# A change to a kernel

A Trainium2 kernel in raw Bass for eight cores. Each change is traced through the code before it is run; then its result is given, and at the end why.

## The inputs

From the reference program:

~~~python
kernel_name = 'mk_sandwich_d1_jaxref_2048_ff61f4'
~~~

The reference program's inputs, by name, type and shape, before any split over the cores:

~~~text
L0_attn_hidden_states: float32 [2, 4096, 2048]
L0_attn_wq: float32 [2048, 2048]
L0_attn_bq: float32 [2048]
L0_attn_wk: float32 [2048, 2048]
L0_attn_bk: float32 [2048]
L0_attn_wv: float32 [2048, 2048]
L0_attn_bv: float32 [2048]
L0_attn_wo: float32 [2048, 2048]
L0_attn_bo: float32 [2048]
L0_ffn_W1: float32 [8192, 2048]
L0_ffn_W2: float32 [2048, 8192]
L0_ffn_W3: float32 [8192, 2048]
~~~

## The kernel

This version passes the check below. Parts that the changes do not touch are left out, as marked.

~~~python
import numpy as np
import ml_dtypes
import contextlib
import concourse.bass as bass
import concourse.mybir as mybir
from concourse.bass_utils import run_bass_kernel_spmd
F32 = mybir.dt.float32
BF16 = mybir.dt.bfloat16
AF = mybir.ActivationFunctionType
ALU = mybir.AluOpType
bfloat16 = ml_dtypes.bfloat16
N_CORES = 8
D = 2048
HF = 8192
NH = 16
DH = 128
SB = 4096
SP = 1024
TAU = SB // 128
EXP_SHIFT = -12.0
EXP_SCALE = float(1.0 / np.sqrt(DH))
EPS = 1e-5
KB = 1024
CHUNKS = ([(n, kind, i) for n in range(3) for kind in "kv" for i in range(4) if (n, kind, i) != (0, "v", 0)]
          + [(3, "v", i) for i in range(4)] + [(3, "qk", 0)])
NC = len(CHUNKS)
DUOS = [(c, i) for c, (n, kind, x) in enumerate(CHUNKS) for i in range(2 if kind == "v" else 1)]
ND = len(DUOS)
FIRST = [min(d for d in range(ND) if DUOS[d][0] == c) for c in range(NC)]
LAST = [max(d for d in range(ND) if DUOS[d][0] == c) for c in range(NC)]
POS = [min(c for c in range(NC) if CHUNKS[c][0] == n) for n in range(4)]
GROUP = [1, 2, 3, 0]
PM, CP, EV = 14, 8, 6
NB = 14
NF = 32
FM = 14
def pair_blocks(w, half):
    n = w.shape[0] // (2 * half)
    t = w.T.reshape(2, 8, 128, n, 2, half).transpose(3, 2, 4, 0, 1, 5)
    return np.ascontiguousarray(t.reshape(n, 128, 32 * half))
# ... lines 41 to 56 left out
def build_program():
    nc = bass.Bass("TRN2", target_bir_lowering=False)
    x_all = nc.dram_tensor("x_all", [SB, D], F32, kind="ExternalInput").ap()
    wqb = nc.dram_tensor("wqb", [8, 128, 4096], F32, kind="ExternalInput").ap()
    wkb = nc.dram_tensor("wkb", [8, 128, 4096], F32, kind="ExternalInput").ap()
    wvb = nc.dram_tensor("wvb", [4, 128, 8192], F32, kind="ExternalInput").ap()
    wob = nc.dram_tensor("wob", [4, 128, 8192], F32, kind="ExternalInput").ap()
    w13 = nc.dram_tensor("w13", [NF, 128, 8192], F32, kind="ExternalInput").ap()
    w2b = nc.dram_tensor("w2b", [16, 128, 8192], F32, kind="ExternalInput").ap()
    bcols = nc.dram_tensor("bcols", [128, 48], F32, kind="ExternalInput").ap()
    brow = nc.dram_tensor("brow", [1, D], F32, kind="ExternalInput").ap()
    consts = nc.dram_tensor("consts", [128, 256], BF16, kind="ExternalInput").ap()
    out = nc.dram_tensor("out", [SP, D], F32, kind="ExternalOutput").ap()
    wk_bf = nc.dram_tensor("wk_bf", [8, 128, 4096], BF16).ap()
    wv_bf = nc.dram_tensor("wv_bf", [4, 128, 8192], BF16).ap()
    wo_bf = nc.dram_tensor("wo_bf", [4, 128, 8192], BF16).ap()
    kd = nc.dram_tensor("kd", [NH, 128, 3072], BF16).ap()
    vd = nc.dram_tensor("vd", [NH, 128, SB], BF16).ap()
    rsd = nc.dram_tensor("rsd", [NH, SP], F32).ap()
    yd = nc.dram_tensor("yd", [SP, D], F32).ap()
    hd = nc.dram_tensor("hd", [64, 128, SP], BF16).ap()
    od = nc.dram_tensor("od", [SP, D], F32).ap()
    sb_const = nc.alloc_sbuf_tensor("sb_const", [128, 8], F32)
# ... lines 80 to 82 left out
    sb_ident = nc.alloc_sbuf_tensor("sb_ident", [128, 128], BF16)
    sb_h128 = nc.alloc_sbuf_tensor("sb_h128", [128, 128], BF16)
    sb_bcol = nc.alloc_sbuf_tensor("sb_bcol", [128, 48], F32)
    sb_ones = nc.alloc_sbuf_tensor("sb_ones", [128, 2], BF16)
    sb_st = nc.alloc_sbuf_tensor("sb_st", [128, 64], F32)
    sb_rc = nc.alloc_sbuf_tensor("sb_rc", [128, 16], F32)
    sb_sh = nc.alloc_sbuf_tensor("sb_sh", [128, 8], F32)
    BASE = 17664
    def at(name, cols, dtype, off):
        return nc.alloc_sbuf_tensor_at(name, [128, cols], dtype, offset=BASE + int(off * KB))
    XB = [at(f"XB{i}", 16 * SP, BF16, 32 * i) for i in range(2)]
    T = at("T", 3 * 4096, BF16, 64)
# ... lines 95 to 100 left out
    attnT = at("attnT", NH * SP, BF16, 0)
# ... lines 102 to 106 left out
    QT = [at(f"QT{i}", SP, BF16, 164 + 2 * i) for i in range(4)]
    K0 = [at(f"K0{i}", SP, BF16, (172, 174, 112, 114)[i]) for i in range(4)]
    VB = [at(f"VB{i}", SB, BF16, 176 + 8 * i) for i in range(2)]
    P = [at(f"P{i}", SP, BF16, 104 + 2 * i) for i in range(4)]
    R = [at(f"R{i}", SP, BF16, 136 + 2 * i) for i in range(7)]
    rinvb = at("rinvb", SP, F32, 198)
    Oun = [at("Oun0", SP, F32, 116), at("Oun1", SP, F32, 202)]
    Wo = at("Wo", 4 * 8192, BF16, 32)
    bo = at("bo", D, F32, 96)
    YB = at("YB", 16 * SP, BF16, 104)
    YT = at("YT", 3 * 4096, BF16, 136)
    ar = [at(f"ar{i}", D, F32, 160 + 8 * i) for i in range(2)]
    xo = at("xo", D, F32, 176)
    yn = at("yn", D, BF16, 184)
    uring = [at(f"uraw{i}", 8192, BF16, 16 * i) for i in range(3)]
    uraw = [at("ufirst", 8192, BF16, 190)] + [uring[f % 3] for f in range(1, NF)]
    uS = [at(f"uS{i}", 6144, BF16, 48 + 12 * i) for i in range(2)]
    us = [[at(f"us{z}{i}", 512, F32, 72 + 6 * z + 2 * i) for i in range(3)] for z in range(2)]
    gt = [at(f"gt{i}", 512, BF16, 84 + i) for i in range(4)]
    hp = [at(f"hp{i}", 512, BF16, 88 + i) for i in range(4)]
    HADDR = [92 + 2 * i for i in range(6)] + [160 + 2 * i for i in range(22)]
# ... lines 128 to 134 left out
    ROWS = (32, 16, 120, 48)
    ob = [at(f"ob{i}", D, F32, a) for i, a in enumerate(ROWS)]
    yb = [at(f"yb{i}", D, F32, a + 8) for i, a in enumerate(ROWS)]
    ps = [nc.alloc_psum_tensor(f"ps{i}", [128, 1024], F32) for i in range(4)]
    def bank(b):
        return ps[b // 2][:, (b % 2) * 512:(b % 2) * 512 + 512]
    WEAVE = ([("P1", (2 * k, 2 * k + 1)) for k in range(4)] + [("P2", (2 * k, 2 * k + 1)) for k in range(4)]
# ... lines 142 to 144 left out
    JOINS = ("P6", "P5", "P3", "P4")
    def weight_part(p, rw, sw, kj, w, off):
        if p in ("P1", "P2", "P4"):
            q = {"P1": 0, "P2": 1, "P4": 3}[p]
            return rw[:, off + q * 8 * w + kj * w:off + q * 8 * w + (kj + 1) * w]
        i = {"P5": 0, "P6": 1, "P7": 2, "P3": 3}[p]
        return sw[:, off + i * 8 * w + kj * w:off + i * 8 * w + (kj + 1) * w]
    def token_part(p, xb, t, kj, c0, n):
        if p in ("P5", "P6", "P4"):
            o = {"P5": 0, "P6": 1, "P4": 2}[p] * 4096 + kj * 512 + c0
            return t[:, o:o + n]
        half, far = {"P1": (0, 0), "P2": (1, 0), "P3": (1, 1), "P7": (0, 1)}[p]
        o = (half * 8 + kj) * SP + far * 512 + c0
        return xb[:, o:o + n]
# ... lines 159 to 183 left out
    BF_TOTAL = bf_count
    NS = len(stores)
# ... lines 186 to 197 left out
    NR = len(reloads)
    reload_at = {z: k for k, (z, kind, i) in enumerate(reloads)}
    hid_ap = {z: (hre[i] if kind == "re" else hslot[pool[i]]) for z, kind, i in reloads} | {(3, s): hslot[place[3, s]] for s in range(16)}
    UNITS = [(ch, g) for ch in range(3) for g in range(4)] + [(3, 1), (3, 2), (3, 0), (3, 3)]
    stack = contextlib.ExitStack()
    def sem(name):
        return stack.enter_context(nc.semaphore(name))
    with stack:
# ... lines 206 to 233 left out
        s_bc = sem("s_bc")
        s_be = sem("s_be")
        s_sc = sem("s_sc")
# ... lines 237 to 241 left out
        s_rc = sem("s_rc")
        s_rst = sem("s_rst")
        s_rb = sem("s_rb")
        s_oe = sem("s_oe")
        s_oa = sem("s_oa")
        s_nrm = sem("s_nrm")
        s_wc = sem("s_wc")
        s_wo = [sem(f"s_wo{i}") for i in range(4)]
        s_bo = sem("s_bo")
        s_xo = sem("s_xo")
        s_om = sem("s_om")
        s_oev = sem("s_oev")
        s_nmr = sem("s_nmr")
        s_y = sem("s_y")
        s_yst = [sem(f"s_yst{i}") for i in range(2)]
        s_yn = sem("s_yn")
        s_ytp = sem("s_ytp")
        s_ytev = sem("s_ytev")
        s_fT = sem("s_fT")
        s_ur = [sem(f"s_ur{i}") for i in range(3)]
        s_uf = sem("s_uf")
# ... lines 263 to 288 left out
        def x_row(m):
            return GROUP[m // 8] * SP + (m % 8) * 128
        def chunk_done(e, c):
            e.wait_ge(s_mm, PM * (LAST[c] + 1))
        def cast_load(c):
            n, kind, i = CHUNKS[c]
            return n == 0 or (n == 1 and kind == "v")
        cast_total = [16 * sum(1 for z in range(c + 1) if z % 2 == c % 2 and (cast_load(z) or CHUNKS[z][1] == "qk")) for c in range(NC)]
        plain_total = [16 * sum(1 for z in range(c + 1) if z % 2 == c % 2 and not cast_load(z)) for c in range(NC)]
        def raw_ready(e, c):
            if cast_total[c]:
                e.wait_ge(s_raw[c % 2], cast_total[c])
            if plain_total[c]:
                e.wait_ge(s_rawp[c % 2], plain_total[c])
        ws_total = [16 * sum(1 for z in range(c + 1) if z % 2 == c % 2 and ((CHUNKS[z][0] == 0 and CHUNKS[z][1] == "k") or (CHUNKS[z][0] == 1 and CHUNKS[z][1] == "v"))) for c in range(NC)]
        def keeps(c):
            n, kind, i = CHUNKS[c]
            return (n == 0 and kind == "k") or (n == 1 and kind == "v")
        def raw_free(e, c):
            if c >= 2:
                chunk_done(e, c - 2)
                if ws_total[c - 2]:
                    e.wait_ge(s_ws[c % 2], ws_total[c - 2])
        def store_done(e, c):
            e.wait_ge(s_st[c % 2], 16 * (c // 2 + 1))
        def up_weights(e, f):
            if f == 0:
                e.wait_ge(s_uf, 16)
            else:
                e.wait_ge(s_ur[f % 3], 16 * ((f + 2) // 3))
        def hst_done(e, k):
            e.wait_ge(s_hst[k % 4], 16 * (k // 4 + 1))
        with nc.Block() as block:
            @block.gpsimd
            def _(e):
                e.dma_start(out=raw[1][:, :], in_=wvb[0]).then_inc(s_rawv, 16)
                for c, (n, kind, i) in enumerate(CHUNKS):
                    if c == 0:
                        e.wait_ge(s_x[5], 16)
                    if c == 1:
# ... lines 329 to 342 left out
                for b in range(2, NB, 2):
# ... lines 344 to 348 left out
                    if b < 10:
                        for z in range(4):
                            e.wait_ge(s_sc, TAU * (b - 1) + 16 * z)
                            e.dma_start(out=wo_bf[b // 2 - 1, :, z * 2048:(z + 1) * 2048],
                                        in_=wob[b // 2 - 1, :, z * 2048:(z + 1) * 2048]).then_inc(s_wc, 16)
                e.wait_ge(s_wc, 16 * 16)
                e.wait_ge(s_pj, 7 * NB)
                e.dma_start(out=bo[:, :], in_=brow[0:1, :].partition_broadcast(128)).then_inc(s_bo, 16)
                for c in range(4):
                    for z in range(4):
                        e.wait_ge(s_sc, TAU * 14 + 4 * (4 * c + z))
                        e.dma_start(out=Wo[:, c * 8192 + z * 2048:c * 8192 + (z + 1) * 2048],
                                    in_=wo_bf[c, :, z * 2048:(z + 1) * 2048]).then_inc(s_wo[c], 16)
                e.wait_ge(s_nrm, NH)
                e.dma_start(out=uraw[0][:, :], in_=w13[0]).then_inc(s_uf, 16)
                for f in range(1, NF):
                    if f == 1:
                        e.wait_ge(s_om, 32)
                    elif f >= 4:
                        e.wait_ge(s_um, FM * (f - 2))
# ... lines 369 to 383 left out
            def _(e):
# ... lines 385 to 387 left out
                def load_x(m):
                    if m >= 6:
                        e.wait_ge(s_xn, max(z for z in range(m) if xbuf[z] == xbuf[m]) + 1)
                    r = x_row(m)
                    e.dma_start(out=xf[xbuf[m]][:, :], in_=x_all[r:r + 128, :]).then_inc(s_x[xbuf[m]], 16)
# ... lines 393 to 441 left out
                def load_k(b):
                    if b == 1:
                        chunk_done(e, NC - 1)
                    else:
                        e.wait_ge(s_pj, 7 * (b - 1))
                    e.dma_start(out=kraw[:, :], in_=wk_bf[b // 2 + 1]).then_inc(s_rk, 16)
                def inverse(h):
                    e.wait_ge(s_rc, h + 1)
                    e.dma_start(out=rsd[h].rearrange("(p s) -> p s", s=8), in_=sb_rc[:, (h % 2) * 8:(h % 2) * 8 + 8]).then_inc(s_rst, 16)
                    e.wait_ge(s_rst, 16 * (h + 1))
                    if h > 0:
                        e.wait_ge(s_nrm, h)
                    e.dma_start(out=rinvb[:, :], in_=rsd[h:h + 1, :].partition_broadcast(128)).then_inc(s_rb, 16)
                load_k(1)
# ... lines 456 to 513 left out
            def _(e):
                def transposes(m, src, s_done, s_free):
                    for jb in range(4):
                        if m > 0:
                            e.wait_ge(s_free, 4 * (m - 1) + jb + 1)
                        for u in range(4):
                            j = 4 * jb + u
                            last = e.matmul(bank(4 + jb)[:, u * 128:(u + 1) * 128], src[:, j * 128:(j + 1) * 128],
                                            sb_ident[:, :], start=(u == 0), stop=(u == 3))
                        last.then_inc(s_done, 1)
                def x_transposes(m):
                    e.wait_ge(s_xn, m + 1)
                    transposes(m, xn[m % 2], s_tp, s_tev)
                e.wait_ge(s_const, 16 * 3)
                def plain_values(m):
                    e.wait_ge(s_tev, 4 * (m + 1))
                    if m >= 4:
                        e.wait_ge(s_vpe, m - 3)
                    w = raw[1].ap().rearrange("p (f j n) -> p j f n", f=2, j=16)
                    for j in range(16):
                        last = e.matmul(bank(m % 4).rearrange("p (f n) -> p f n", f=2),
                                        XB[0][:, j * SP + m * 128:j * SP + (m + 1) * 128], w[:, j], start=(j == 0), stop=(j == 15))
                    last.then_inc(s_vp, 1)
# ... lines 537 to 601 left out
                def scores(m):
                    h, t = divmod(m, TAU)
                    if t == 0:
                        e.wait_ge(s_km[h % 2], 16 * (h // 2 + 1))
                        if h >= 2:
                            b = 2 * (h // 2) - 2
                            e.wait_ge(s_be, 3 * (b + 1))
                            e.wait_ge(s_bc, 4 * (b + 1))
                    if t == 24 and h >= 2:
                        b = 2 * (h // 2) - 1
                        e.wait_ge(s_be, 3 * (b + 1))
                        e.wait_ge(s_bc, 4 * (b + 1))
                    if m >= 2:
                        e.wait_ge(s_exp, m - 1)
                    left = km[h % 2][:, t * 128:(t + 1) * 128] if t < 24 else K0[h % 4][:, (t - 24) * 128:(t - 23) * 128]
                    for hh in range(2):
                        last = e.matmul(ps[m % 2][:, hh * 512:(hh + 1) * 512], left, QT[h % 4][:, hh * 512:(hh + 1) * 512],
                                        start=True, stop=True)
                    last.then_inc(s_sc, 1)
                def woven(b, t):
                    p, steps = WEAVE[t]
                    if steps[0] == 0:
                        if p == "P1":
                            if b % 2 == 0:
                                e.wait_ge(s_rq, 16 * (b // 2 + 1))
                            else:
                                e.wait_ge(s_rk, 16 * (b // 2 + 1))
                            if b > 0:
                                e.wait_ge(s_bc, 4 * b)
                        elif p == "P2":
                            if b > 0:
                                e.wait_ge(s_be, 3 * b)
                        elif p == "P6":
                            e.wait_ge(s_bS, 4 * b + 2)
                            e.wait_ge(s_bc, 4 * b + 1)
                        elif p == "P7":
                            e.wait_ge(s_bS, 4 * b + 3)
                            e.wait_ge(s_be, 3 * b + 1)
                            if b > 0:
                                e.wait_ge(s_rc, b)
                        elif p == "P5":
                            e.wait_ge(s_bc, 4 * b + 2)
                        elif p == "P3":
                            e.wait_ge(s_bS, 4 * b + 4)
                            e.wait_ge(s_bc, 4 * b + 3)
                        else:
                            e.wait_ge(s_be, 3 * b + 2)
                    if b % 2 == 0:
                        rw, sw = qraw[min(b, 1)], qS[min(b, 1)]
                    else:
                        rw, sw = kraw, kS
                    dst = bank(7 if p in ("P2", "P7", "P4") else 6)
                    for kj in steps:
                        last = e.matmul(dst, weight_part(p, rw, sw, kj, 128, 0), token_part(p, XB[1], T, kj, 0, 512),
                                        start=(p in ("P1", "P2", "P7") and kj == 0), stop=(kj == 7),
                                        skip_group_check=p in JOINS)
                    if steps[-1] == 7:
                        last.then_inc(s_pj, 1)
                def row_sums(h):
                    e.wait_ge(s_tree, 14 * (h + 1))
                    if h + 1 < NB:
                        e.wait_ge(s_be, 3 * (h + 1) + 1)
                    else:
                        e.wait_ge(s_be, 3 * NB)
                    if h >= 1:
                        e.wait_ge(s_rc, h)
                    f0 = 2 * (h % 2)
                    for f in range(2):
                        src = R[f0 + f].ap().rearrange("p (q s) -> p s q", s=8)
                        for s in range(8):
                            last = e.matmul(bank(7)[:, s:s + 1], src[:, s, :], sb_ones[:, 0:1],
                                            start=(f == 0 and s == 0), stop=(f == 1 and s == 7))
                    last.then_inc(s_rs, 1)
                def values(m):
                    h, t = divmod(m, TAU)
                    if t == 0:
                        e.wait_ge(s_vb[h % 2], 16 * (h // 2 + 1))
                        if h >= 1:
                            e.wait_ge(s_oe, h)
                            e.wait_ge(s_oa, h)
                    e.wait_ge(s_exp, m + 1)
                    for hh in range(2):
                        last = e.matmul(bank(4 + hh), VB[h % 2][:, t * 128:(t + 1) * 128], P[m % 4][:, hh * 512:(hh + 1) * 512],
                                        start=(t == 0), stop=(t == TAU - 1))
                    last.then_inc(s_pv, 1)
                scores(0)
                for m in range(NH * TAU):
                    h, t = divmod(m, TAU)
                    if m + 1 < NH * TAU:
                        scores(m + 1)
                    if h < NB:
                        woven(h, t)
                    if t == 10 and h >= 1:
                        row_sums(h - 1)
                    if m >= 1:
                        values(m - 1)
                values(NH * TAU - 1)
                def y_transposes(i):
                    e.wait_ge(s_yn, i + 1)
                    transposes(i, yn, s_ytp, s_ytev)
                def output_part(i, c, heads):
                    for k in heads:
                        last = e.matmul(bank(c), attnT[:, k * SP + i * 128:k * SP + (i + 1) * 128],
                                        Wo[:, c * 8192 + k * 512:c * 8192 + (k + 1) * 512], start=(k == 0), stop=(k == NH - 1))
                    return last
                for i in range(8):
                    if i == 0:
                        e.wait_ge(s_nrm, NH - 1)
                        for c in range(4):
                            if c == 2:
                                row_sums(NH - 1)
                            e.wait_ge(s_wo[c], 16 * 4)
                            output_part(0, c, range(NH - 1))
                        e.wait_ge(s_nrm, NH)
                        for c in range(4):
                            output_part(0, c, [NH - 1]).then_inc(s_om, 1)
                        e.wait_ge(s_oe, NH)
                        e.wait_ge(s_oa, NH)
                        e.wait_ge(s_rc, NH)
                    else:
                        for c in range(4):
                            if c == 1 and i >= 2:
                                y_transposes(i - 2)
                            e.wait_ge(s_oev, 4 * (i - 1) + c + 1)
                            output_part(i, c, range(NH)).then_inc(s_om, 1)
                y_transposes(6)
                def up_product(f, p, which, b):
                    sw = uS[f % 2]
                    rw = uraw[f]
                    for kj in range(8):
                        if p in ("P1", "P2", "P4", "P7"):
                            q = {"P1": 0, "P2": 1, "P7": 2, "P4": 3}[p]
                            left = rw[:, which * 4096 + q * 1024 + kj * 128:which * 4096 + q * 1024 + (kj + 1) * 128]
                        else:
                            q = {"P5": 0, "P6": 1, "P3": 2}[p]
                            left = sw[:, which * 3072 + q * 1024 + kj * 128:which * 3072 + q * 1024 + (kj + 1) * 128]
                        last = e.matmul(bank(b), left, token_part(p, YB, YT, kj, 0, 512),
                                        start=(p in ("P1", "P2", "P7") and kj == 0), stop=(kj == 7),
                                            skip_group_check=p in JOINS)
                    last.then_inc(s_um, 1)
                def hadamard(f):
                    for k in range(4):
                        e.wait_ge(s_uh, 4 * f + (1, 3, 4, 2)[k])
                        if f > 0:
                            e.wait_ge(s_he, 4 * (f - 1) + k + 1)
                        e.matmul(bank(4 + k), sb_h128[:, :], hp[k][:, :], start=True, stop=True).then_inc(s_hm, 1)
                for f in range(NF):
# ... lines 749 to 751 left out
                    else:
                        e.wait_ge(s_ytev, 16)
                        e.wait_ge(s_oev, 29)
                    up_product(f, "P1", 0, 0)
                    if f > 0:
                        e.wait_ge(s_uh, 4 * (f - 1) + 3)
                    else:
                        e.wait_ge(s_oev, 31)
                    up_product(f, "P1", 1, 2)
                    for w in range(2):
                        if f > 0:
                            e.wait_ge(s_ua, 6 * (f - 1) + 5 + w)
                        else:
                            e.wait_ge(s_oev, 30 + 2 * w)
                        up_product(f, "P2", w, 2 * w + 1)
                    if f == 0:
# ... lines 768 to 796 left out
                seen = set()
                def term(u, j, q, r, first, last):
                    g = UNITS[u][1]
                    tile = (q, 4 * g + j)
                    if tile not in seen:
                        seen.add(tile)
                        if q == 3:
                            e.wait_ge(s_bf, BF_TOTAL)
                        else:
                            k = reload_at[tile]
                            e.wait_ge(s_hr[k % 4], 16 * (k // 4 + 1))
                    return e.matmul(bank(r), hid_ap[tile][:, r * 128:(r + 1) * 128],
                                    comb[u][:, q * 2048 + j * 512:q * 2048 + (j + 1) * 512], start=first, stop=last)
# ... lines 810 to 851 left out
                def root(m):
                    b = (m % 2) * 32
                    e.wait_ge(s_var, m + 1)
                    e.activation(sb_st[:, b + 26:b + 27], sb_st[:, b + 25:b + 26], AF.Sqrt, bias=EPS).then_inc(s_std, 1)
                def columns(dst, jb, i):
                    return dst.ap().rearrange("p (j t) -> p j t", t=SP)[:, 4 * jb:4 * jb + 4, i * 128:(i + 1) * 128]
                def turned(m, dst, i, s_done, s_free):
                    for jb in range(4):
                        e.wait_ge(s_done, 4 * m + jb + 1)
                        e.copy(columns(dst, jb, i), bank(4 + jb).rearrange("p (j t) -> p j t", t=128)).then_inc(s_free, 1)
                e.wait_ge(s_memset, 4)
                e.wait_ge(s_const, 16 * 3)
                def values_out(m):
                    e.wait_ge(s_vp, m + 1)
                    e.copy(stg[1].ap().rearrange("p (h t k) -> p h t k", h=4, k=128)[:, :, m, :],
                           bank(m % 4).rearrange("p (h k) -> p h k", k=128)).then_inc(s_vpe, 1)
# ... lines 868 to 877 left out
                    def keep(which, j, p, b):
                        e.wait_ge(s_mm, PM * d + p + which + 1)
                        if d > 0:
                            e.wait_ge(s_ev, EV * (d - 1) + (1, 5, 3)[j] + which)
                        e.copy(sc[which][j][:, 0:width], bank(b)[:, 0:width]).then_inc(s_cp, 1)
# ... lines 883 to 955 left out
                def had_out(f):
                    q, p = divmod(f, 8)
                    if f == 0:
                        for z in range(2):
                            e.wait_ge(s_yst[z], 16 * 4)
                    for k in range(4):
                        tile, far = divmod(k, 2)
                        slot, after = made[q, 2 * p + tile]
                        e.wait_ge(s_hm, 4 * f + k + 1)
                        if far == 0 and after is not None:
                            hst_done(e, after)
                        e.copy(hslot[slot][:, far * 512:(far + 1) * 512], bank(4 + k)).then_inc(s_he, 1)
                for f in range(NF):
                    def keep_up(which, j, p, b):
                        e.wait_ge(s_um, FM * f + p + which + 1)
                        if f > 0:
                            if which == 0:
                                e.wait_ge(s_us, 4 * (f - 1) + (1, 4, 2)[j])
                            else:
                                e.wait_ge(s_uh, 4 * (f - 1) + (1, 4, 2)[j])
                        e.copy(us[which][j][:, :], bank(b)).then_inc(s_uc, 1)
                    def silu(k, src):
                        if f > 0:
                            e.wait_ge(s_uh, 4 * (f - 1) + (1, 3, 4, 2)[k])
                        e.activation(gt[k][:, :], src, AF.Silu).then_inc(s_us, 1)
# ... lines 981 to 1016 left out
            def _(e):
                count = [0]
                def ordered(inst):
                    inst.then_inc(s_dve, 1)
                    count[0] += 1
                    e.wait_ge(s_dve, count[0])
                def stats(m, src):
                    b = (m % 2) * 32
                    for i in range(4):
                        last = e.bn_stats(sb_st[:, b + i * 6:b + (i + 1) * 6], src[:, i * 512:(i + 1) * 512])
                    ordered(last)
                    e.bn_aggr(sb_st[:, b + 24:b + 26], sb_st[:, b:b + 24]).then_inc(s_var, 1)
                def inverse(m):
                    b = (m % 2) * 32
                    e.wait_ge(s_std, m + 1)
                    e.wait_ge(s_var, m + 1)
                    ordered(e.reciprocal(sb_st[:, b + 27:b + 28], sb_st[:, b + 26:b + 27]))
                def shift(m):
                    b = (m % 2) * 32
                    return e.tensor_scalar(sb_st[:, b + 28:b + 29], sb_st[:, b + 24:b + 25], sb_st[:, b + 27:b + 28], -1.0, ALU.mult, ALU.mult)
# ... lines 1037 to 1040 left out
                def x_stats(m):
                    e.wait_ge(s_x[xbuf[m]], 16 * (xuse[m] + 1))
                    stats(m, xf[xbuf[m]])
                def x_norm(m):
                    b = (m % 2) * 32
                    inverse(m)
                    if m >= 2:
                        e.wait_ge(s_tp, 4 * (m - 1))
                    e.tensor_scalar(xn[m % 2][:, :], xf[xbuf[m]][:, :], sb_st[:, b + 24:b + 25], sb_st[:, b + 27:b + 28],
                                    ALU.subtract, ALU.mult).then_inc(s_xn, 1)
# ... lines 1051 to 1064 left out
                def token_sums(xb, t, c0, n, s_sum, base):
                    b3 = xb.ap().rearrange("p (j t) -> p j t", t=SP)
                    t3 = t.ap().rearrange("p (q j t) -> p q j t", q=3, t=512)
                    b11, b12 = b3[:, 0:8, c0:c0 + n], b3[:, 0:8, 512 + c0:512 + c0 + n]
                    b21, b22 = b3[:, 8:16, c0:c0 + n], b3[:, 8:16, 512 + c0:512 + c0 + n]
                    t1, t2, t4 = (t3[:, q, :, c0:c0 + n] for q in range(3))
                    e.tensor_tensor(t1, b12, b11, ALU.subtract).then_inc(s_sum, 1)
                    e.wait_ge(s_sum, base + 1)
                    e.tensor_tensor(t2, b22, t1, ALU.subtract).then_inc(s_sum, 1)
                    e.tensor_tensor(b12, b22, b12, ALU.subtract).then_inc(s_sum, 1)
                    e.wait_ge(s_sum, base + 2)
                    e.tensor_tensor(t4, b21, t2, ALU.subtract).then_inc(s_sum, 1)
# ... lines 1077 to 1082 left out
                for d, (c, part) in enumerate(DUOS):
# ... lines 1084 to 1092 left out
                    def total(which, j, p):
# ... lines 1094 to 1097 left out
                        if kind == "v":
                            h0, t = (0, 2 * part + which) if j == 0 else (2, 2 * part + which + (4 if j == 1 else 0))
                            dst = stg[c % 2].ap().rearrange("p (h t k) -> p h t k", h=4, k=128)[:, h0:h0 + 2, t, :]
                            e.tensor_tensor(dst, src.rearrange("p (h k) -> p h k", k=128), kept.rearrange("p (h k) -> p h k", k=128),
                                            ALU.add).then_inc(s_ev, 1)
                            return
                        second, far = (j > 0), (512 if j == 1 else 0)
# ... lines 1105 to 1108 left out
                        else:
                            dst = (QT if which == 0 else K0)[second][:, far:far + 512]
                            bias = sb_bcol[:, 16 * which + second:16 * which + second + 1]
                        e.scalar_tensor_tensor(dst, src, bias, kept, ALU.add, ALU.add).then_inc(s_ev, 1)
                    if c >= 2 and kind != "qk" and d == FIRST[c]:
                        store_done(e, c - 2)
# ... lines 1115 to 1131 left out
                def block_sums(b):
                    if b % 2 == 0:
                        rw, sw = qraw[min(b, 1)], qS[min(b, 1)]
                        e.wait_ge(s_rq, 16 * (b // 2 + 1))
                    else:
                        rw, sw = kraw, kS
                        e.wait_ge(s_rk, 16 * (b // 2 + 1))
                    if b >= 3:
                        e.wait_ge(s_pj, 7 * (b - 1))
                    a, s = rw.ap().rearrange("p (q n) -> p q n", q=4), sw.ap().rearrange("p (q n) -> p q n", q=4)
                    e.tensor_tensor(s[:, 0, :], a[:, 2, :], a[:, 3, :], ALU.add).then_inc(s_bS, 1)
                    e.wait_ge(s_bS, 4 * b + 1)
                    e.tensor_tensor(s[:, 1, :], s[:, 0, :], a[:, 0, :], ALU.subtract).then_inc(s_bS, 1)
                    e.tensor_tensor(s[:, 2, :], a[:, 0, :], a[:, 2, :], ALU.subtract).then_inc(s_bS, 1)
                    e.wait_ge(s_bS, 4 * b + 2)
                    e.tensor_tensor(s[:, 3, :], a[:, 1, :], s[:, 1, :], ALU.subtract).then_inc(s_bS, 1)
                def block_total(b, j):
                    e.wait_ge(s_pj, 7 * b + (2, 5, 7)[j])
                    e.wait_ge(s_bc, 4 * b + (1, 3, 2)[j])
                    hd0 = 2 * (b // 2) + 2 + (j > 0)
                    dst, bc = (QT, 0) if b % 2 == 0 else (K0, 16)
                    far = 512 if j == 1 else 0
                    e.scalar_tensor_tensor(dst[hd0 % 4][:, far:far + 512], bank(7), sb_bcol[:, bc + hd0:bc + hd0 + 1],
                                           sc[0][(0, 2, 1)[j]][:, :], ALU.add, ALU.add).then_inc(s_be, 1)
                def out_half(h):
                    e.wait_ge(s_pv, TAU * (h + 1))
                    if h >= 2:
                        e.wait_ge(s_nrm, h - 1)
                    e.tensor_copy(Oun[h % 2][:, 0:512], bank(4)).then_inc(s_oe, 1)
                def normalise(h):
                    e.wait_ge(s_rb, 16 * (h + 1))
                    e.wait_ge(s_oe, h + 1)
                    e.wait_ge(s_oa, h + 1)
                    ordered(e.tensor_tensor(Oun[h % 2][:, :], Oun[h % 2][:, :], rinvb[:, :], ALU.mult))
                    e.tensor_scalar_add(attnT[:, h * SP:(h + 1) * SP], Oun[h % 2][:, :], sb_bcol[:, 32 + h:33 + h]).then_inc(s_nrm, 1)
                def recip(h):
                    e.wait_ge(s_rs, h + 1)
                    if h >= 2:
                        e.wait_ge(s_rst, 16 * (h - 1))
                    e.reciprocal(sb_rc[:, (h % 2) * 8:(h % 2) * 8 + 8], bank(7)[:, 0:8]).then_inc(s_rc, 1)
                e.wait_ge(s_memset, 4)
                block_sums(0)
                tree = [0]
                for h in range(NH):
                    f0, f1 = R[2 * (h % 2)], R[2 * (h % 2) + 1]
                    ra, rb, rd = R[4], R[5], R[6]
                    def pair(dst, i):
                        m = h * TAU + 2 * i
                        e.wait_ge(s_exp, m + 2)
                        e.wait_ge(s_tree, tree[0])
                        e.tensor_tensor(dst[:, :], P[m % 4][:, :], P[(m + 1) % 4][:, :], ALU.add).then_inc(s_pair, 1)
                    def fold(dst, src):
                        e.wait_ge(s_pair, pairs_done)
                        e.wait_ge(s_tree, tree[0])
                        e.tensor_tensor(dst[:, :], dst[:, :], src[:, :], ALU.add).then_inc(s_tree, 1)
                        tree[0] += 1
                    for i in range(16):
# ... lines 1189 to 1210 left out
                            block_total(h, 0)
                        if i == 4 and h >= 1:
                            recip(h - 1)
                        if i == 8 and h + 1 < NB:
                            block_sums(h + 1)
                        if i == 10 and h < NB:
                            block_total(h, 1)
                        if i == 13 and h >= 1:
                            normalise(h - 1)
                recip(NH - 1)
                normalise(NH - 1)
                def y_quarters(i):
                    c0 = (i - 4) * 128
                    b3 = YB.ap().rearrange("p (j t) -> p j t", t=SP)
                    t3 = YT.ap().rearrange("p (q j t) -> p q j t", q=3, t=512)
                    b11, b12 = b3[:, 0:8, c0:c0 + 128], b3[:, 0:8, 512 + c0:640 + c0]
                    b21, b22 = b3[:, 8:16, c0:c0 + 128], b3[:, 8:16, 512 + c0:640 + c0]
                    return b11, b12, b21, b22, [t3[:, q, :, c0:c0 + 128] for q in range(3)]
                def first_sums(i):
                    e.wait_ge(s_ytev, 4 * (i + 1))
                    b11, b12, b21, b22, t = y_quarters(i)
                    e.tensor_tensor(t[0], b12, b11, ALU.subtract).then_inc(s_fT, 1)
                    e.wait_ge(s_fT, 2 * (i - 4) + 1)
                    e.tensor_tensor(t[1], b22, t[0], ALU.subtract).then_inc(s_fT, 1)
                def last_sums(i):
                    b11, b12, b21, b22, t = y_quarters(i)
                    e.wait_ge(s_fT, 2 * (i - 4) + 2)
                    e.tensor_tensor(b12, b22, b12, ALU.subtract).then_inc(s_fT, 1)
                    e.tensor_tensor(t[2], b21, t[1], ALU.subtract).then_inc(s_fT, 1)
                e.wait_ge(s_bo, 16)
                for i in range(8):
                    n1, n2 = 32 + 2 * i, 33 + 2 * i
                    b = (n1 % 2) * 32
                    a = ar[i % 2]
                    if i >= 2:
                        e.wait_ge(s_yst[i % 2], 16 * (i // 2))
                        e.wait_ge(s_yn, i - 1)
                    for c in range(4):
                        e.wait_ge(s_om, 4 * i + c + 1)
                        e.tensor_tensor(a[:, c * 512:(c + 1) * 512], bank(c), bo[:, c * 512:(c + 1) * 512], ALU.add).then_inc(s_oev, 1)
                        if c >= 1:
                            e.wait_ge(s_oev, 4 * i + c)
                            e.bn_stats(sb_st[:, b + (c - 1) * 6:b + c * 6], a[:, (c - 1) * 512:c * 512])
                    e.wait_ge(s_oev, 4 * i + 4)
                    ordered(e.bn_stats(sb_st[:, b + 18:b + 24], a[:, 1536:2048]))
                    e.bn_aggr(sb_st[:, b + 24:b + 26], sb_st[:, b:b + 24]).then_inc(s_var, 1)
                    inverse(n1)
                    e.wait_ge(s_xo, 16 * (i + 1))
                    e.scalar_tensor_tensor(a[:, :], a[:, :], sb_st[:, b + 27:b + 28], xo[:, :], ALU.mult, ALU.add).then_inc(s_y, 1)
                    e.tensor_scalar(sb_sh[:, i:i + 1], sb_st[:, b + 24:b + 25], sb_st[:, b + 27:b + 28], 1.0, ALU.mult, ALU.mult)
                    e.wait_ge(s_y, i + 1)
# ... lines 1262 to 1266 left out
                def up_parts(f, w):
                    a = uraw[f][:, w * 4096:(w + 1) * 4096].rearrange("p (q n) -> p q n", q=4)
                    s = uS[f % 2][:, w * 3072:(w + 1) * 3072].rearrange("p (q n) -> p q n", q=3)
                    return a, s
                def first_parts(f):
                    if f >= 2:
                        e.wait_ge(s_um, FM * (f - 1))
                    up_weights(e, f)
                    for w in range(2):
                        a, s = up_parts(f, w)
                        e.tensor_tensor(s[:, 0, :], a[:, 2, :], a[:, 3, :], ALU.add).then_inc(s_uS, 1)
                        e.wait_ge(s_uS, 8 * f + 2 * w + 1)
                        e.tensor_tensor(s[:, 1, :], s[:, 0, :], a[:, 0, :], ALU.subtract).then_inc(s_uS, 1)
                def last_parts(f):
                    for w in range(2):
                        a, s = up_parts(f, w)
                        e.wait_ge(s_uS, 8 * f + 2 * w + 2)
                        e.tensor_tensor(a[:, 2, :], a[:, 0, :], a[:, 2, :], ALU.subtract).then_inc(s_uS, 1)
                    e.wait_ge(s_uS, 8 * f + 4)
                    for w in range(2):
                        a, s = up_parts(f, w)
                        e.tensor_tensor(s[:, 2, :], a[:, 1, :], s[:, 1, :], ALU.subtract).then_inc(s_uS, 1)
                bf = [0]
                def butterflies(w):
                    for sa, sb, sp, need, made_by in moves[w]:
                        e.wait_ge(s_he, 4 * made_by + 4)
                        if max(need, bf[0] - 2) > 0:
                            e.wait_ge(s_bf, max(need, bf[0] - 2))
                        a, b, t = hslot[sa][:, :], hslot[sb][:, :], hslot[sp][:, :]
                        e.tensor_tensor(t, a, b, ALU.subtract).then_inc(s_bf, 1)
                        e.tensor_tensor(a, a, b, ALU.add).then_inc(s_bf, 1)
                        bf[0] += 2
                def up_total(f, which, j, p):
                    e.wait_ge(s_um, FM * f + p + which + 1)
                    e.wait_ge(s_uc, 6 * f + (1, 5, 3)[j] + which)
                    kept = us[which][(0, 2, 1)[j]]
                    e.tensor_tensor(kept[:, :], bank(2 * which + 1), kept[:, :], ALU.add).then_inc(s_ua, 1)
                def gated(f, k, s_need, lin):
                    e.wait_ge(s_us, 4 * f + s_need)
                    if f > 0:
                        e.wait_ge(s_hm, 4 * (f - 1) + k + 1)
                    e.tensor_tensor(hp[k][:, :], gt[k][:, :], lin, ALU.mult).then_inc(s_uh, 1)
                def combine(u):
# ... lines 1310 to 1312 left out
                    c = [cm[:, q * 2048:(q + 1) * 2048] for q in range(4)]
                    e.tensor_tensor(c[0], w[0], w[1], ALU.add).then_inc(s_cb, 1)
                    e.tensor_tensor(c[1], w[0], w[1], ALU.subtract).then_inc(s_cb, 1)
                    e.wait_ge(s_cb, 8 * u + 2)
                    e.tensor_tensor(w[0], w[2], w[3], ALU.add).then_inc(s_cb, 1)
                    e.tensor_tensor(w[1], w[2], w[3], ALU.subtract).then_inc(s_cb, 1)
                    e.wait_ge(s_cb, 8 * u + 3)
# ... lines 1320 to 1322 left out
                    e.wait_ge(s_cb, 8 * u + 5)
                    e.tensor_tensor(c[0], c[0], w[0], ALU.add).then_inc(s_cb, 1)
                    e.wait_ge(s_cb, 8 * u + 6)
                    e.tensor_tensor(c[1], c[1], w[1], ALU.add).then_inc(s_cb, 1)
                first_sums(5)
                first_sums(6)
# ... lines 1329 to 1355 left out
                def comb_free(u):
                    v = 12 if u == 15 else u - 2
                    if v in (3, 7, 11):
                        e.wait_ge(s_dm, 8 * (v // 4 + 1))
                    else:
                        e.wait_ge(s_dk, [x for x in range(16) if x % 4 != 3 and x < 14].index(v) + 1)
                def row_stats(k):
                    ch, r = divmod(k, 8)
                    e.wait_ge(s_de, k + 1)
                    e.bn_stats(sb_dst[:, r * 24 + ch * 6:r * 24 + ch * 6 + 6], dstg[k % 4][:, :]).then_inc(s_dbn, 1)
# ... lines 1366 to 1390 left out
def _hadamard(n):
    M = np.array([[1.0]], dtype=np.float64)
    while M.shape[0] < n:
        M = np.block([[M, M], [M, -M]])
    return M
def kernel(L0_attn_hidden_states, L0_attn_wq, L0_attn_bq, L0_attn_wk,
# ... lines 1397 to 1399 left out
    B, S, _ = x.shape
    def f32(a):
        return np.asarray(a, dtype=np.float32)
    def columns(a):
        return f32(a).reshape(NH, 128).T
# ... lines 1405 to 1428 left out
~~~

## The check

Each version is built for the chip and then run in the instruction-level simulator with its race detector on. The run must end, and the outputs must be finite and agree with the reference within bounds. A version can fail by a data race, a semaphore race, a deadlock, NaN or inf, wrong values, a read of memory that it has not written, or a refusal by the build. The simulator fills memory that was never written with NaN and refuses most reads of bytes that still belong to an earlier tile. The race detector takes semaphore waits and drains, with what follows from them, as order. Queue order serves between TensorE's matmuls and transposes, except in the row-tile case below; on another engine it does not order a compute instruction's write after an earlier compute instruction's read, whatever the distance. It also counts as data races, when nothing orders them, two engines on one PSUM bank and 32-partition quadrant, reads included; two matmuls from different row tiles of one tiling mode into one bank and quadrant; and two Pool instructions in which different Q7 cores both read or both write the same 16 partitions, the cores being counted from each operand's start partition. A wait on an engine's compute instruction covers its earlier compute instructions. Most reads of SBUF or PSUM bytes last written under another tensor's name are refused, padding included.

## Change 1, to the kernel above

~~~diff
--- before.py
+++ after.py
@@ -113,6 +113,7 @@
     Oun = [at("Oun0", SP, F32, 116), at("Oun1", SP, F32, 202)]
     Wo = at("Wo", 4 * 8192, BF16, 32)
     bo = at("bo", D, F32, 96)
+    early = [at(f"early{c}", 512, F32, 120 + 2 * c) for c in range(4)]
     YB = at("YB", 16 * SP, BF16, 104)
     YT = at("YT", 3 * 4096, BF16, 136)
     ar = [at(f"ar{i}", D, F32, 160 + 8 * i) for i in range(2)]
@@ -250,6 +251,8 @@
         s_bo = sem("s_bo")
         s_xo = sem("s_xo")
         s_om = sem("s_om")
+        s_pm = sem("s_pm")
+        s_pe = sem("s_pe")
         s_oev = sem("s_oev")
         s_nmr = sem("s_nmr")
         s_y = sem("s_y")
@@ -316,6 +319,10 @@
                 e.wait_ge(s_uf, 16)
             else:
                 e.wait_ge(s_ur[f % 3], 16 * ((f + 2) // 3))
+        BEGIN = 14 * TAU + 10
+        EARLY = (14, 14, 14, 12)
+        def output_bank(i, c):
+            return bank((6, 4, 5, 7)[c] if i == 1 else c)
         def hst_done(e, k):
             e.wait_ge(s_hst[k % 4], 16 * (k // 4 + 1))
         with nc.Block() as block:
@@ -356,7 +363,7 @@
                 e.dma_start(out=bo[:, :], in_=brow[0:1, :].partition_broadcast(128)).then_inc(s_bo, 16)
                 for c in range(4):
                     for z in range(4):
-                        e.wait_ge(s_sc, TAU * 14 + 4 * (4 * c + z))
+                        e.wait_ge(s_sc, TAU * 14 + (z if c == 0 else 3 * (4 * c + z) - 8))
                         e.dma_start(out=Wo[:, c * 8192 + z * 2048:c * 8192 + (z + 1) * 2048],
                                     in_=wo_bf[c, :, z * 2048:(z + 1) * 2048]).then_inc(s_wo[c], 16)
                 e.wait_ge(s_nrm, NH)
@@ -657,7 +664,29 @@
                                         skip_group_check=p in JOINS)
                     if steps[-1] == 7:
                         last.then_inc(s_pj, 1)
+                def early_output(m):
+                    c, k = divmod(m - BEGIN, 14)
+                    if k == 0:
+                        e.wait_ge(s_wo[c], 16 * 4)
+                        if c < 2:
+                            e.wait_ge(s_bc, 4 * NB)
+                            e.wait_ge(s_be, 3 * NB)
+                            e.wait_ge(s_nrm, 14)
+                        else:
+                            e.wait_ge(s_pe, c - 1)
+                        if c == 1:
+                            e.wait_ge(s_rc, 14)
+                        if c == 3:
+                            e.wait_ge(s_rc, 15)
+                    x = e.matmul(bank(6 + c % 2), attnT[:, k * SP:k * SP + 128], Wo[:, c * 8192 + k * 512:c * 8192 + (k + 1) * 512],
+                                 start=(k == 0), stop=(k == EARLY[c] - 1))
+                    if k == EARLY[c] - 1:
+                        x.then_inc(s_pm, 1)
                 def row_sums(h):
+                    if h == 14:
+                        e.wait_ge(s_pe, 2)
+                    if h == 15:
+                        e.wait_ge(s_pe, 4)
                     e.wait_ge(s_tree, 14 * (h + 1))
                     if h + 1 < NB:
                         e.wait_ge(s_be, 3 * (h + 1) + 1)
@@ -691,6 +720,8 @@
                         scores(m + 1)
                     if h < NB:
                         woven(h, t)
+                    elif m >= BEGIN:
+                        early_output(m)
                     if t == 10 and h >= 1:
                         row_sums(h - 1)
                     if m >= 1:
@@ -701,29 +732,33 @@
                     transposes(i, yn, s_ytp, s_ytev)
                 def output_part(i, c, heads):
                     for k in heads:
-                        last = e.matmul(bank(c), attnT[:, k * SP + i * 128:k * SP + (i + 1) * 128],
-                                        Wo[:, c * 8192 + k * 512:c * 8192 + (k + 1) * 512], start=(k == 0), stop=(k == NH - 1))
+                        last = e.matmul(output_bank(i, c), attnT[:, k * SP + i * 128:k * SP + (i + 1) * 128],
+                                        Wo[:, c * 8192 + k * 512:c * 8192 + (k + 1) * 512],
+                                        start=(k == (EARLY[c] if i == 0 else 0)), stop=(k == NH - 1))
                     return last
-                for i in range(8):
-                    if i == 0:
-                        e.wait_ge(s_nrm, NH - 1)
-                        for c in range(4):
-                            if c == 2:
-                                row_sums(NH - 1)
-                            e.wait_ge(s_wo[c], 16 * 4)
-                            output_part(0, c, range(NH - 1))
-                        e.wait_ge(s_nrm, NH)
-                        for c in range(4):
-                            output_part(0, c, [NH - 1]).then_inc(s_om, 1)
-                        e.wait_ge(s_oe, NH)
-                        e.wait_ge(s_oa, NH)
-                        e.wait_ge(s_rc, NH)
-                    else:
-                        for c in range(4):
-                            if c == 1 and i >= 2:
-                                y_transposes(i - 2)
-                            e.wait_ge(s_oev, 4 * (i - 1) + c + 1)
-                            output_part(i, c, range(NH)).then_inc(s_om, 1)
+                e.wait_ge(s_nrm, NH - 1)
+                for c in range(4):
+                    output_part(0, c, range(EARLY[c], NH - 1))
+                e.wait_ge(s_pe, 3)
+                output_part(1, 0, range(NH - 1))
+                e.wait_ge(s_oe, NH)
+                e.wait_ge(s_oa, NH)
+                output_part(1, 1, range(NH - 1))
+                row_sums(NH - 1)
+                output_part(1, 2, range(NH - 1))
+                e.wait_ge(s_rc, NH)
+                output_part(1, 3, range(NH - 1))
+                e.wait_ge(s_nrm, NH)
+                for i in range(2):
+                    for c in range(4):
+                        output_part(i, c, [NH - 1]).then_inc(s_om, 1)
+                for i in range(2, 8):
+                    for c in range(4):
+                        if c == 1:
+                            e.wait_ge(s_oev, 8)
+                            y_transposes(i - 2)
+                        e.wait_ge(s_oev, 4 * (i - 1 if i > 2 else 0) + c + 1)
+                        output_part(i, c, range(NH)).then_inc(s_om, 1)
                 y_transposes(6)
                 def up_product(f, p, which, b):
                     sw = uS[f % 2]
@@ -1171,6 +1206,10 @@
                     e.reciprocal(sb_rc[:, (h % 2) * 8:(h % 2) * 8 + 8], bank(7)[:, 0:8]).then_inc(s_rc, 1)
                 e.wait_ge(s_memset, 4)
                 block_sums(0)
+                def early_out(c):
+                    e.wait_ge(s_bo, 16)
+                    e.wait_ge(s_pm, c + 1)
+                    e.tensor_tensor(early[c][:, :], bank(6 + c % 2), bo[:, c * 512:(c + 1) * 512], ALU.add).then_inc(s_pe, 1)
                 tree = [0]
                 for h in range(NH):
                     f0, f1 = R[2 * (h % 2)], R[2 * (h % 2) + 1]
@@ -1217,6 +1256,11 @@
                             block_total(h, 1)
                         if i == 13 and h >= 1:
                             normalise(h - 1)
+                        if h >= 14:
+                            for c in range(4):
+                                if (BEGIN + 14 * c + EARLY[c] - 14 * TAU) // 2 + 1 == 16 * (h - 14) + i:
+                                    early_out(c)
+                early_out(3)
                 recip(NH - 1)
                 normalise(NH - 1)
                 def y_quarters(i):
@@ -1237,7 +1281,7 @@
                     e.wait_ge(s_fT, 2 * (i - 4) + 2)
                     e.tensor_tensor(b12, b22, b12, ALU.subtract).then_inc(s_fT, 1)
                     e.tensor_tensor(t[2], b21, t[1], ALU.subtract).then_inc(s_fT, 1)
-                e.wait_ge(s_bo, 16)
+                e.wait_ge(s_pe, 4)
                 for i in range(8):
                     n1, n2 = 32 + 2 * i, 33 + 2 * i
                     b = (n1 % 2) * 32
@@ -1247,7 +1291,8 @@
                         e.wait_ge(s_yn, i - 1)
                     for c in range(4):
                         e.wait_ge(s_om, 4 * i + c + 1)
-                        e.tensor_tensor(a[:, c * 512:(c + 1) * 512], bank(c), bo[:, c * 512:(c + 1) * 512], ALU.add).then_inc(s_oev, 1)
+                        bias = early[c][:, :] if i == 0 else bo[:, c * 512:(c + 1) * 512]
+                        e.tensor_tensor(a[:, c * 512:(c + 1) * 512], output_bank(i, c), bias, ALU.add).then_inc(s_oev, 1)
                         if c >= 1:
                             e.wait_ge(s_oev, 4 * i + c)
                             e.bn_stats(sb_st[:, b + (c - 1) * 6:b + c * 6], a[:, (c - 1) * 512:c * 512])
~~~

### Trace

1. Hunks, in order.
- `early`: four F32 [128, 512] tiles at 120, 122, 124 and 126 KB, 2 KB each.
- Semaphores `s_pm` and `s_pe`.
- `BEGIN = 14 * TAU + 10` = 458, `EARLY = (14, 14, 14, 12)`, `output_bank` (row tile 1 goes to banks 6, 4, 5, 7).
- Pool: the `s_sc` thresholds for the `Wo` loads move earlier.
- TensorE: `early_output(m)` into banks 6 and 7, with waits on `s_wo`, `s_bc`, `s_be`, `s_nrm`, `s_pe`, `s_rc`; `row_sums` gains waits on `s_pe`; the main loop calls `early_output` from m = 458.
- TensorE tail: row tiles 0 and 1 are run with 15 heads each, then head 15; tiles 2 to 7 get new `s_oev` waits.
- VectorE: `early_out(c)` writes `early[c]` and increments `s_pe`; it is called from the pair loop and once after it; the later loop waits `s_pe` 4 and reads `early` and `output_bank`.

2. Space and ownership of `early`. It spans 120 to 128 KB. `Oun0` is 4 KB at 116 and ends at 120; `P` covers 104 to 112; the last two `K0` tiles cover 112 to 116; `R` starts at 136. `YB` covers 104 to 136 and therefore overlaps `early`. Some tiles of the weaving are allocated on left-out lines, so earlier tenants cannot all be named. Can a `YB` write hit `early` before it is read? `YB` is written after `y_transposes(0)`, which now follows `e.wait_ge(s_oev, 8)`; the four reads of `early` are increments 1 to 4. That line closes it.

3. Pool thresholds. For c = 0 they are 448, 449, 450, 451. For c = 1, `3 * (4 * c + z) - 8` gives 4, 7, 10, 13, so 452 to 461. For c = 3 the last is 448 + 37 = 485. At iteration m = 458 TensorE has issued `scores(459)`, so `s_sc` can reach 460 without further help, and the four loads of `s_wo[0]` need only 451. The wait `s_wo[0]` 64 is satisfiable. The reuse of the bytes of `XB[1]` and `T` is held by `e.wait_ge(s_pj, 7 * NB)`, which stands before these loads.

4. First trip of `early_output`, m = 458, which is h = 14, t = 10. `divmod(0, 14)` gives c = 0, k = 0. Waits: `s_wo[0]` 64 (step 3), `s_bc` 56 and `s_be` 42 (blocks 0 to 13, all from the weaving of heads 0 to 13, finished by then), and `e.wait_ge(s_nrm, 14)`. Who supplies the 14th increment of `s_nrm`? The increment is in `normalise(h)`: `e.tensor_scalar_add(attnT[...]).then_inc(s_nrm, 1)`, one per head. The 14th is `normalise(13)`.

5. When does `normalise(13)` run? VectorE calls it by `if i == 13 and h >= 1: normalise(h - 1)`, so in h = 14, i = 13. `normalise(12)` in h = 13 leaves `s_nrm` at 13. Its first wait is `e.wait_ge(s_rb, 16 * (h + 1))`, here 224. That comes from `inverse(13)` on the DMA-issuing queue, which begins with `e.wait_ge(s_rc, h + 1)`, that is 14. `s_rc` 14 comes from `recip(13)`, called in h = 14 at i = 4, whose first wait is `e.wait_ge(s_rs, h + 1)`, that is 14. `s_rs` 14 is the last matmul of `row_sums(13)`.

6. Where does `row_sums(13)` stand on TensorE? In the loop body of m = 458:
`elif m >= BEGIN: early_output(m)` comes first, then `if t == 10 and h >= 1: row_sums(h - 1)`. With h = 14 and t = 10 that is `row_sums(13)`, in the same iteration and after `early_output(458)`. The engine's wait on `s_nrm` 14 thus stands in front of the only instruction that leads to it. The Trainium skill says each engine has its own instruction stream with its own program counter, and its page on TensorE lets only LDWEIGHTS be pulled ahead while MATMULs stay in program order. So `row_sums(13)` cannot pass the wait.

7. Could the count of `s_nrm` be larger than assumed, so that 14 is met earlier? Other users test it: `out_half` waits `s_nrm` h - 1 for `Oun` of head h - 2; `inverse(h)` waits h before `rinvb` is reloaded; the tail waits NH - 1 before heads 0 to 14 and NH before head 15. All agree with one increment per head. An extra increment elsewhere would let these waits pass too early in the passing version. The cycle is therefore: TensorE waits for `s_nrm` 14, `normalise(13)` needs `s_rb`, that needs `s_rc` 14, that needs `s_rs` 14, that needs TensorE to go on. No timing changes it.

8. Does the pair loop independently need TensorE? `pair(dst, 13)` for h = 14 waits `s_exp` 448 + 26 + 2 = 476, hence `scores(475)`, issued in iteration 474. So even without `row_sums`, `normalise(13)` lies behind scores that TensorE has not issued at 458. The wait is too early by either route.

9. A later place, were the first not there: `row_sums(14)` at m = 490 has `if h == 14: e.wait_ge(s_pe, 2)`. The second `s_pe` is `early_out(1)`, placed where (458 + 14 + 14 - 448) // 2 + 1 = 20 equals 16 * (h - 14) + i, so h = 15, i = 4. In that iteration `recip(14)` stands before it and waits `s_rs` 15, which is `row_sums(14)`. VectorE would wait in `recip(14)` while TensorE waits for an `early_out` behind it: a second cycle, of the same kind.

10. Middle of `early_output` for bank use. c = 1 starts at m = 472 in bank 7 after `s_rc` 14, so the bank's row sums of head 13 would have been read. c = 2 reuses bank 6 after `s_pe` 1 and c = 3 reuses bank 7 after `s_pe` 2 and `s_rc` 15. c = 3 has k from 0 to 11, m = 500 to 511, which matches the loop's end at 512. These are sound as orders but are never reached.

11. The tail. Tile 0 restarts banks 0 to 3 at head `EARLY[c]`, and `early[c]`, which holds the earlier heads plus `bo`, is added in the evacuation. Tile 1 uses banks 6, 4, 5, 7, guarded by `s_pe` 3, by `s_oe` and `s_oa` NH, and for bank 7 by `s_rc` NH. Tile 2 waits `s_oev` 1 to 4 on banks 0 to 3, and tiles from 3 on wait 4 * (i - 1) + c + 1. The transposes into banks 4 to 7 wait `s_oev` 8, after tile 1 is read out. No first-met fault arises here.

12. Weighing. New VectorE operands are one PSUM input plus one SBUF input, which is legal. The fault met first is the cycle at m = 458, through `e.wait_ge(s_nrm, 14)` placed before `row_sums(13)`. It holds on every schedule, and the cycle of step 9 stands behind it. The forecast is that the run stops with TensorE, VectorE and the DMA-issuing queue waiting on each other.

Verdict before the run: it deadlocks (chance of passing: 3 in 100).

### Result

The version deadlocked.

~~~text
DeadlockException: Deadlock detected!
simulate(): machine quiescent with 5 timeline(s) still parked — deadlock:
  Core 0: DVE waits for PE, PE waits for DVE.
  Core 0: DVE is stuck at I-27997 (EventSemaphore, just before kernel.py:1206): s_rs (Sem146) is 13 and must be >= 14. PE I-11917 (Matmult, kernel.py:701) would add 1, but comes 20 instructions after I-11897, where PE is stuck; 2 more instructions would add to it.
  Core 0: PE is stuck at I-11897 (EventSemaphore, just before kernel.py:681): s_nrm (Sem152) is 13 and must be >= 14. DVE I-28057 (TensorScalarPtr, kernel.py:1201) would add 1, but comes 60 instructions after I-27997, where DVE is stuck; 2 more instructions would add to it.
  Core 0: SP is stuck at I-808 (EventSemaphore, just before kernel.py:457): s_rc (Sem147) is 13 and must be >= 14. DVE I-27999 (Reciprocal, kernel.py:1206) would add 1, but comes 2 instructions after I-27997, where DVE is stuck; 2 more instructions would add to it.
  Core 0: ACT is stuck at I-23074 (EventSemaphore, just before kernel.py:955): s_sc (Sem141) is 460 and must be >= 461. PE I-11923 (Matmult, kernel.py:625) would add 1, but comes 26 instructions after I-11897, where PE is stuck; 51 more instructions would add to it.
  Core 0: PL is stuck at I-316 (EventSemaphore, just before kernel.py:367): s_sc (Sem141) is 460 and must be >= 461. PE I-11923 (Matmult, kernel.py:625) would add 1, but comes 26 instructions after I-11897, where PE is stuck; 51 more instructions would add to it.
~~~

## Trying a fix

Steps 5, 6 and 8 found it: `s_nrm` 13 below 14 is the wait of `early_output` at m = 458; `s_rs` and `s_rc` 13 are steps 5 and 6's links. Step 8 forbids head 13 in all of c = 0; step 9's cycle needs `early_out(1)` before `recip(14)`.

~~~diff
--- before.py
+++ after.py
@@ -321,5 +321,5 @@
                 e.wait_ge(s_ur[f % 3], 16 * ((f + 2) // 3))
         BEGIN = 14 * TAU + 10
-        EARLY = (14, 14, 14, 12)
+        EARLY = (13, 14, 14, 12)
         def output_bank(i, c):
             return bank((6, 4, 5, 7)[c] if i == 1 else c)
@@ -667,4 +667,8 @@
                 def early_output(m):
                     c, k = divmod(m - BEGIN, 14)
+                    if k >= EARLY[c]:
+                        return
+                    if c == 1 and k == 13:
+                        e.wait_ge(s_nrm, 14)
                     if k == 0:
                         e.wait_ge(s_wo[c], 16 * 4)
@@ -672,5 +676,5 @@
                             e.wait_ge(s_bc, 4 * NB)
                             e.wait_ge(s_be, 3 * NB)
-                            e.wait_ge(s_nrm, 14)
+                            e.wait_ge(s_nrm, 13)
                         else:
                             e.wait_ge(s_pe, c - 1)
@@ -1259,5 +1263,5 @@
                         if h >= 14:
                             for c in range(4):
-                                if (BEGIN + 14 * c + EARLY[c] - 14 * TAU) // 2 + 1 == 16 * (h - 14) + i:
+                                if (BEGIN + 14 * c + EARLY[c] - 14 * TAU) // 2 == 16 * (h - 14) + i:
                                     early_out(c)
                 early_out(3)
~~~

`s_nrm` 13 precedes m = 458, and head 13 is first read at m = 485, past the scores its normalisation needs. The `early_out` calls fall in slots 11, 19 and 26, so `s_pe` 2 precedes `recip(14)` in slot 20. The tail starts column 0 at head 13, keeping every sum complete. The remaining risks are left-out tenants of 120 to 128 KB and the order of left-out VectorE steps; both look likely to be safe. Chance of passing: 85 in 100.

The patched version passed the check.

The pass confirms the new order: heads 0 to 12 before `s_nrm` 14, head 13 from m = 485, and `early_out(1)` in slot 19, ahead of `recip(14)`. It is a cure (the patched version was not run on a chip). Given up is one early product: head 13 of column 0 returns to the tail, and m = 471 stays empty. The bytes from 120 to 128 KB and the order of some VectorE steps were judged likely safe, though both rest on left-out lines. The hunks were not tested singly.

## Why change 1 failed

At m = 458 `e.wait_ge(s_nrm, 14)` stands on TensorE ahead of `row_sums(13)`, from which the 14th increment follows. An engine can wait for a count from another engine only where each of its own instructions in that count's chain of producers stands before the wait. The ground is the code's order, the Trainium skill's overview, where each engine has its own instruction stream and synchronises through semaphores, and its TensorE page, where MATMULs stay in program order. Before the change, TensorE's own waits on `s_nrm` stood in the tail, behind `row_sums(13)` and `row_sums(14)`. A chip would hang too (not run).

The trace in hindsight. The forecast was right; steps 5 and 6 decided it. Step 1 is false where it says of the tail "row tiles 0 and 1 are run with 15 heads each": there tile 0 runs `range(EARLY[c], NH - 1)`, one head for c = 0 to 2 and three for c = 3. Step 6 goes too far in calling `row_sums(13)` "the only instruction that leads to it": by step 8 the scores up to `scores(475)`, not all issued at m = 458, lead to it too. The result settles step 4's `s_bc` and `s_be` waits, whose totals lie partly on left-out lines: PE passed them. It also settles step 3's 460.

Step 9's second cycle was never reached in a run. The patched version lacks it: (458 + 14 + 14 - 448) // 2 = 19, so `early_out(1)` runs at h = 15, i = 3, ahead of `recip(14)`.

To carry over. When work is moved earlier on one engine behind a count from another, trace that count's producer back through every engine and see whether the chain includes an instruction that now stands after the wait on the first engine.
